# A change to a kernel

A Trainium2 kernel in Tile for eight cores. Each change is traced through the code before it is run; then its result is given, and at the end why.

## The reference

~~~python
import numpy as np
import jax
import jax.numpy as jnp
def _softmax(x, axis=-1):
    return jax.nn.softmax(x, axis=axis)
def _gelu(x):
    return jax.nn.gelu(x, approximate=True)
def _silu(x):
    return jax.nn.silu(x)
def _sigmoid(x):
    return jax.nn.sigmoid(x)
def _layernorm(x, axis=-1, eps=1e-05):
    m = jnp.mean(x, axis=axis, keepdims=True)
    v = jnp.var(x, axis=axis, keepdims=True)
    return (x - m) / jnp.sqrt(v + eps)
def _scatter_add(tgt, idx, src, axis=0):
    return tgt.at[idx].add(src)
def _segment_sum(src, seg, n):
    return jax.ops.segment_sum(src, seg, n)
kernel_name = 'mk_adaln_d1_jaxref_r8_92bda3'
def setup_float32(seed: int=0):
    np.random.seed(seed)
    _w = jnp.asarray
    def _L0_attn_setup():
        import jax, jax.numpy as jnp
        import numpy as np
        import math
        N_HEADS = 16
        def _rope_tables(seq_len, head_dim):
            pos = jnp.arange(seq_len, dtype=jnp.float32)
            freqs = jnp.exp(jnp.arange(0, head_dim, 2, dtype=jnp.float32) * (-math.log(10000.0) / head_dim))
            angles = pos[:, None] * freqs[None, :]
            cos_emb = jnp.zeros((seq_len, head_dim), jnp.float32).at[:, 0::2].set(jnp.cos(angles))
            sin_emb = jnp.zeros((seq_len, head_dim), jnp.float32).at[:, 1::2].set(jnp.sin(angles))
            return (cos_emb, sin_emb)
        key = jax.random.key(0)
        ks = jax.random.split(key, 5)
        B, S, D = (2, 256, 128)
        scale = 1.0 / math.sqrt(D)
        return {'x': jax.random.normal(ks[0], (B, S, D), jnp.float32), 'Wq': jax.random.normal(ks[1], (D, D), jnp.float32) * scale, 'Wk': jax.random.normal(ks[2], (D, D), jnp.float32) * scale, 'Wv': jax.random.normal(ks[3], (D, D), jnp.float32) * scale, 'Wo': jax.random.normal(ks[4], (D, D), jnp.float32) * scale}
    _L0_attn_in = _L0_attn_setup()
    def _L0_ffn_setup():
        import jax, jax.numpy as jnp
        import numpy as np
        B, T, D, E, H, K = (2, 256, 128, 8, 512, 2)
        key = jax.random.key(0)
        ks = jax.random.split(key, 8)
        s = 0.02
        return {'x': jax.random.normal(ks[0], (B, T, D), jnp.float32), 'rw1': jax.random.normal(ks[1], (D, D), jnp.float32) * s, 'rb1': jnp.zeros((D,), jnp.float32), 'rw2': jax.random.normal(ks[2], (D, E), jnp.float32) * s, 'rb2': jnp.zeros((E,), jnp.float32), 'we1': jax.random.normal(ks[3], (E, D, H), jnp.float32) * s, 'be1': jnp.zeros((E, H), jnp.float32), 'we2': jax.random.normal(ks[4], (E, H, D), jnp.float32) * s, 'be2': jnp.zeros((E, D), jnp.float32)}
    _L0_ffn_in = _L0_ffn_setup()
    _L0_c = _w((lambda *s: np.random.randn(*s).astype(np.float32) * 0.05)(4, 128))
    _L0_wmod = _w((lambda *s: np.random.randn(*s).astype(np.float32) * 0.05)(128, 6 * 128) * 128 ** (-0.5))
    _d = {'L0_attn_x': _L0_attn_in['x'], 'L0_attn_Wq': _L0_attn_in['Wq'], 'L0_attn_Wk': _L0_attn_in['Wk'], 'L0_attn_Wv': _L0_attn_in['Wv'], 'L0_attn_Wo': _L0_attn_in['Wo'], 'L0_ffn_rw1': _L0_ffn_in['rw1'], 'L0_ffn_rb1': _L0_ffn_in['rb1'], 'L0_ffn_rw2': _L0_ffn_in['rw2'], 'L0_ffn_rb2': _L0_ffn_in['rb2'], 'L0_ffn_we1': _L0_ffn_in['we1'], 'L0_ffn_be1': _L0_ffn_in['be1'], 'L0_ffn_we2': _L0_ffn_in['we2'], 'L0_ffn_be2': _L0_ffn_in['be2'], 'L0_c': _L0_c, 'L0_wmod': _L0_wmod}
    _x0 = _d['L0_attn_x']
    _d['L0_attn_x'] = jax.random.normal(jax.random.fold_in(jax.random.key(0), 1), (4, 1024, 128), dtype=_x0.dtype)
    del _x0
    return _d
def reference_float32(L0_attn_x, L0_attn_Wq, L0_attn_Wk, L0_attn_Wv, L0_attn_Wo, L0_ffn_rw1, L0_ffn_rb1, L0_ffn_rw2, L0_ffn_rb2, L0_ffn_we1, L0_ffn_be1, L0_ffn_we2, L0_ffn_be2, L0_c, L0_wmod):
    def _L0_attn_ref(x, Wq, Wk, Wv, Wo):
        import jax, jax.numpy as jnp
        import numpy as np
        import math
        N_HEADS = 16
        def _rope_tables(seq_len, head_dim):
            pos = jnp.arange(seq_len, dtype=jnp.float32)
            freqs = jnp.exp(jnp.arange(0, head_dim, 2, dtype=jnp.float32) * (-math.log(10000.0) / head_dim))
            angles = pos[:, None] * freqs[None, :]
            cos_emb = jnp.zeros((seq_len, head_dim), jnp.float32).at[:, 0::2].set(jnp.cos(angles))
            sin_emb = jnp.zeros((seq_len, head_dim), jnp.float32).at[:, 1::2].set(jnp.sin(angles))
            return (cos_emb, sin_emb)
        B, S, D = x.shape
        H = N_HEADS
        hd = D // H
        q = (x @ Wq.T).reshape(B, S, H, hd)
        k = (x @ Wk.T).reshape(B, S, H, hd)
        v = (x @ Wv.T).reshape(B, S, H, hd)
        cos_emb, sin_emb = _rope_tables(S, hd)
        cos = cos_emb[None, :, None, :]
        sin = sin_emb[None, :, None, :]
        q = q * cos - jnp.roll(q, 1, axis=-1) * sin
        k = k * cos - jnp.roll(k, 1, axis=-1) * sin
        q = q.transpose(0, 2, 1, 3)
        k = k.transpose(0, 2, 1, 3)
        v = v.transpose(0, 2, 1, 3)
        scores = jnp.einsum('bhqd,bhkd->bhqk', q, k) / math.sqrt(hd)
        attn = jax.nn.softmax(scores, axis=-1)
        ctx = jnp.einsum('bhqk,bhkd->bhqd', attn, v)
        ctx = ctx.transpose(0, 2, 1, 3).reshape(B, S, D)
        return ctx @ Wo.T
    def _L0_ffn_ref(x, rw1, rb1, rw2, rb2, we1, be1, we2, be2):
        import jax, jax.numpy as jnp
        import numpy as np
        B, T, D, E, H, K = (2, 256, 128, 8, 512, 2)
        b, t, d = x.shape
        xt = x.reshape(b * t, d)
        n = xt.shape[0]
        logits = jax.nn.silu(xt @ rw1 + rb1) @ rw2 + rb2
        _, idx = jax.lax.top_k(logits, K)
        mask = jnp.zeros((n, E), bool).at[jnp.arange(n)[:, None], idx].set(True)
        w = jax.nn.softmax(jnp.where(mask, logits, -jnp.inf), axis=1)
        h = jax.nn.silu(jnp.einsum('nd,edh->enh', xt, we1) + be1[:, None, :])
        eo = jnp.einsum('enh,ehd->end', h, we2) + be2[:, None, :]
        y = xt + jnp.einsum('ne,end->nd', w, eo)
        return y.reshape(b, t, d)
    x = L0_attn_x
    mod = (_silu(L0_c) @ L0_wmod).reshape(L0_c.shape[0], 6, 1, -1)
    sa, ca, ga, sb, cb, gb = (mod[:, 0], mod[:, 1], mod[:, 2], mod[:, 3], mod[:, 4], mod[:, 5])
    ga = (2 * (ga >= 0) - 1) * jnp.maximum(jnp.abs(ga), 0.25)
    gb = (2 * (gb >= 0) - 1) * jnp.maximum(jnp.abs(gb), 0.25)
    h = _layernorm(x, axis=-1) * (1 + ca) + sa
    x = x + ga * _L0_attn_ref(h, L0_attn_Wq, L0_attn_Wk, L0_attn_Wv, L0_attn_Wo)
    h = _layernorm(x, axis=-1) * (1 + cb) + sb
    x = x + gb * _L0_ffn_ref(h, L0_ffn_rw1, L0_ffn_rb1, L0_ffn_rw2, L0_ffn_rb2, L0_ffn_we1, L0_ffn_be1, L0_ffn_we2, L0_ffn_be2)
    return x
_drawn_inputs = setup_float32
def setup_float32(seed=0):
    import zlib
    import numpy as np
    out = dict(_drawn_inputs(seed))
    spreads = {'L0_ffn_rb1': (0.0, 0.8),
     'L0_ffn_rb2': (0.0, 0.396),
     'L0_ffn_be1': (0.0, 0.8),
     'L0_ffn_be2': (0.0, 2.0)}
    factors = {'L0_attn_Wq': 6.361,
     'L0_attn_Wk': 6.312,
     'L0_attn_Wv': 4.394,
     'L0_attn_Wo': 4.568,
     'L0_ffn_rw1': 5.123,
     'L0_ffn_rw2': 5.31,
     'L0_ffn_we1': 6.286,
     'L0_ffn_we2': 5.646}
    for name, (base, spread) in spreads.items():
        noise = np.random.default_rng([zlib.crc32(name.encode()), seed]).standard_normal(out[name].shape)
        drawn = base * np.exp(spread * noise) if base else spread * noise
        out[name] = jnp.asarray(drawn.astype(out[name].dtype))
    for name, factor in factors.items():
        out[name] = (out[name] * factor).astype(out[name].dtype)
    return out
def setup_inputs():
    return {k: jnp.asarray(v).astype(jnp.bfloat16) for k, v in setup_float32(0).items()}
def reference(**inputs):
    out = reference_float32(**{k: v.astype(jnp.float32) for k, v in inputs.items()})
    return jax.tree.map(lambda v: v.astype(jnp.bfloat16), out)
~~~

## The kernel

This version passes the check below. Parts that the changes do not touch are left out, as marked.

~~~python
import math
from collections import deque
from contextlib import ExitStack
import numpy as np
import concourse.bass as bass
from concourse import mybir
F32 = mybir.dt.float32
F32R = mybir.dt.float32r
BF = mybir.dt.bfloat16
AF = mybir.ActivationFunctionType
OP = mybir.AluOpType
AX = mybir.AxisListType
PSUM = bass.MemoryType.PSUM
ET = mybir.EngineType
D = 128
NT = 8
NQ = 4
NH = 16
# ... lines 19 to 26 stand in the diff
def _rope_table():
    pos = np.arange(1024, dtype=np.float32)
    fr = np.exp(np.arange(0, HD, 2, dtype=np.float32) * np.float32(-math.log(10000.0) / HD)).astype(np.float32)
    ang = (pos[:, None] * fr[None, :]).astype(np.float32)
# ... lines 31 to 40 left out
def kernel(tc, ins, outs):
# ... lines 42 to 45 left out
    const_d = nc.inline_tensor(_const_table(), name="const_table")
    own0 = (nc.sync.partition_id() % 2) * 512
    own_t = (nc.gpsimd.partition_id() % 2) * 4
    with ExitStack() as es:
        cst = es.enter_context(tc.sbuf_pool(name="cst", bufs=1))
        wrk = es.enter_context(tc.sbuf_pool(name="wrk", bufs=2))
        pex = es.enter_context(tc.tile_pool(name="pex", bufs=3, space=PSUM))
        pmx = es.enter_context(tc.tile_pool(name="pmx", bufs=2, space=PSUM))
        pms = es.enter_context(tc.tile_pool(name="pms", bufs=1, space=PSUM))
        es.enter_context(tc.manual_schedule(engines={ET.PE, ET.DVE, ET.Activation, ET.Pool}))
        def ex1(shape=(128, 512), dt=F32):
            return pex.tile(list(shape), dt, tag="ex", name="ex")
        def mx2():
            return pmx.tile([128, 2, 512], F32, tag="mx", name="mx")
        def ms1(shape, dt=F32):
            return pms.tile(list(shape), dt, tag="ms", name="ms")
        def rows(t, n):
            return t.rearrange("(t p) d -> p t d", p=128)
        xt = cst.tile([128, NT, 128], BF, name="xt")
# ... lines 65 to 75 left out
        tab = cst.tile([128, NT, 8], F32, name="tab")
        tabq = cst.tile([128, NQ, 8], F32, name="tabq")
# ... lines 78 to 81 left out
        xq = cst.tile([128, NQ, 128], BF, name="xq")
# ... lines 83 to 92 left out
        be2b = cst.tile([1, NE, 128], BF, name="be2b")
        nc.sync.dma_start(out=be2b[:], in_=ins["L0_ffn_be2"][:, :].rearrange("(o e) d -> o e d", o=1))
        nc.sync.dma_start(out=xq[:], in_=rows(x[0, bass.ds(own0, 512), :], 4))
        we1 = cst.tile([128, NE, 512], BF, name="we1")
        we2 = cst.tile([128, NE, 4, 128], BF, name="we2")
        for e in range(0, NE, 4):
            nc.sync.dma_start(out=we2[:, e:e + 4], in_=ins["L0_ffn_we2"][e:e + 4].rearrange("e (b p) d -> p (e b) d", p=128).rearrange("p (e b) d -> p e b d", b=4))
        for e0 in (0, 4):
            nc.sync.dma_start(out=we1[:, e0:e0 + 4, :], in_=ins["L0_ffn_we1"][e0:e0 + 4].rearrange("e d h -> d e h"))
        idf, maskE, maskO, epsc, nhalf = cf[:, 0:128], cf[:, 128:129], cf[:, 129:130], cf[:, 130:131], cf[:, 131:132]
# ... lines 103 to 115 stand in the diff
        onesb = cst.tile([1, 2, 128], BF, name="onesb")
        nc.gpsimd.memset(onesb[:, 0, :], 2.0)
        nc.gpsimd.memset(onesb[:, 1, :], 1.0)
        idb = cst.tile([128, 128], BF, name="idb")
        sc = cst.tile([128, 2], F32, name="sc")
        sch = cst.tile([128, 2], BF, name="sch")
        nc.scalar.activation(sc[:, 0:1], cb[:], AF.Tanh, scale=0.5)
        nc.scalar.activation(warm[:, 0:1], warm[:, 1:2], AF.Sqrt)
        nc.vector.tensor_copy(idb[:], idf)
        nc.vector.tensor_scalar(sc[:, 0:1], sc[:, 0:1], 1.0, 0.5, OP.add, OP.mult)
        nc.vector.tensor_tensor(sc[:, 1:2], sc[:, 0:1], cb[:], OP.mult)
        st = cst.tile([128, NT, 6], F32, name="st")
        mv = cst.tile([128, NT, 2], F32, name="mv")
        rs = cst.tile([128, NT], F32, name="rs")
        def stats(t4):
            for t in range(4 * t4, 4 * t4 + 4):
                nc.vector.bn_stats(st[:, t, :], xt[:, t, :])
            for t in range(4 * t4, 4 * t4 + 4):
                nc.vector.bn_aggr(mv[:, t, :], st[:, t, :])
            nc.scalar.activation(rs[:, 4 * t4:4 * t4 + 4], mv[:, 4 * t4:4 * t4 + 4, 1], AF.Sqrt, bias=epsc)
        stats(0)
        nc.vector.tensor_copy(sch[:, 0:1], sc[:, 1:2])
        nc.vector.reciprocal(rs[:, 0:4], rs[:, 0:4])
# ... lines 139 to 141 left out
        sa, ca1, sb, cb1 = mod[:, 0:1], mod[:, 1:2], mod[:, 3:4], mod[:, 4:5]
# ... lines 143 to 157 left out
        wps = ex1([128, 3, 128], BF)
        for i in range(3):
            nc.tensor.transpose(wps[:, i, :], wqkv[:, i, :], idb[:])
        nc.scalar.copy(W[:, 0:64], wps[:, 0, 0::2])
        nc.scalar.copy(W[:, 64:192], wps[:, 1, :])
        nc.scalar.mul(W[:, 192:256], wps[:, 2, 0::2], 1.0 / math.sqrt(HD))
        nc.vector.tensor_copy(mod[:], mps[:])
        nc.vector.tensor_scalar(mod[:, 1:5:3], mod[:, 1:5:3], 1.0, None, OP.add)
        transpose_h(0, xh0)
        stats(1)
        nc.vector.reciprocal(rs[:, 4:8], rs[:, 4:8])
        xh1 = [make_xh(t, nc.gpsimd if t == 7 else nc.vector) for t in range(4, 8)]
        kr = cst.tile([128, NT, NH, 8], F32, name="kr")
        qr = cst.tile([128, NQ, NH, 8], F32, name="qr")
        def kv(t4):
            pr = mx2()
            prv = pr[:].rearrange("p a (t c) -> p (a t) c", t=2)
            for i in range(4):
                nc.tensor.matmul(prv[:, i, 0:192], lhsT=hT[:, 4 * t4 + i, :], rhs=W[:, 0:192], start=True, stop=True)
            return prv
        def rope(src, dst, tb, t0):
            s4 = slice(t0, t0 + 4)
# ... lines 180 to 185 stand in the diff
        def spin(n):
            for _ in range(n):
                nc.tensor.matmul(wm[:], lhsT=idb[:], rhs=xt[:, 0:4, :].rearrange("p t d -> p (t d)"), start=True, stop=True)
        p0 = kv(0)
        transpose_h(1, xh1)
# ... lines 191 to 196 stand in the diff
        spin(3)
        pq = ex1([128, 4, 64])
        for i in range(4):
# ... lines 200 to 209 stand in the diff
            if g == 0:
                vcopy(p1, 1)
            nc.scalar.copy(QN[:, g, :, :, 0:8], qr[:, :, hs, :])
            nc.gpsimd.tensor_copy(KN[:, g, :, :, 16:24], kr[:, :, hs, :])
            nc.gpsimd.tensor_copy(QN[:, g, :, :, 8:16], qr[:, :, hs, :])
        def split_b(g, eng):
# ... lines 216 to 250 stand in the diff
        gbcb, gbsb = gm[:, 4:5], gm[:, 5:6]
        woT = cst.tile([128, 128], BF, name="woT")
        wos = cst.tile([128, 128], BF, name="wos")
# ... lines 254 to 258 left out
        GB = cst.tile([128, 3, 128], F32, name="GB")
        w2s = cst.tile([128, NE, 4, 128], BF, name="w2s")
        be2s = cst.tile([1, NE, 128], BF, name="be2s")
        be1T = pk[:, 0:32]
        rb1 = pk[:, 32:33]
        def gates():
            g2, m2 = gm[:, 0:2], mod[:, 2:6:3]
            nc.vector.tensor_scalar(gm[:, 2:4], m2, 0.0, 2.0, OP.is_ge, OP.mult)
            nc.vector.scalar_tensor_tensor(g2, m2, -1.0, m2, OP.mult, OP.max)
            nc.vector.tensor_scalar(g2, g2, 0.25, None, OP.max)
            nc.vector.scalar_tensor_tensor(g2, gm[:, 2:4], -1.0, g2, OP.add, OP.mult)
        def gates_pool():
            nc.gpsimd.tensor_tensor(gbcb, gb, cb1, OP.mult)
            nc.gpsimd.tensor_tensor(gbsb, gb, sb, OP.mult)
            nc.gpsimd.tensor_scalar(wos[:], wo[:], ga, None, OP.mult)
            for i, s in enumerate((gb, gbcb, gbsb)):
                nc.gpsimd.tensor_scalar(dg[:, i, :], idf, s, None, OP.mult)
            nc.gpsimd.tensor_copy(rw1[:], rw1b[:])
            nc.gpsimd.tensor_scalar(rw2[:], rw2b[:], 0.5, None, OP.mult)
            nc.gpsimd.tensor_copy(rb2[:], rb2b[:])
# ... lines 279 to 295 stand in the diff
                nc.gpsimd.tensor_tensor(be2s[:], be2b[:], GB[0:1, 0, :].unsqueeze(1).to_broadcast([1, NE, 128]), OP.mult)
        ctx = cst.tile([128, NQ, NH, 8], BF, name="ctx")
        x1 = cst.tile([128, NQ, 128], F32, name="x1")
        h2T = cst.tile([128, 512], F32, name="h2T")
        h2b = cst.tile([128, 512], BF, name="h2b")
        wts = cst.tile([128, NQ, 8], F32, name="wts")
        acc = cst.tile([128, NQ, 128], F32, name="acc")
        acc2 = cst.tile([128, NQ, 128], F32, name="acc2")
        fin = cst.tile([128, NQ, 128], BF, name="fin")
# ... lines 305 to 317 stand in the diff
            def s2():
                ap_ = ps()
                nc.tensor.matmul(ap_, lhsT=idb[:], rhs=xq[:, qt, :], start=True, stop=False)
# ... lines 321 to 327 stand in the diff
                nc.vector.bn_stats(st2[:, 0:6], d["x1"])
                nc.vector.bn_aggr(st2[:, 6:8], st2[:, 0:6])
                r2 = wrk.tile([128, 2], F32, tag="r2", name="r2")
                nc.gpsimd.tensor_scalar(r2[:, 0:1], st2[:, 7:8], EPS, None, OP.add)
                nc.gpsimd.tensor_tensor(r2[:, 1:2], r2[:, 0:1], nhalf, OP.pow)
                if tail:
                    nc.vector.tensor_copy(x1[:, qt, :], d["x1"])
                d["st2"], d["r2"] = st2, r2
            def s3a():
                d["xh2"] = wrk.tile([128, 128], F32, tag="xh2", name="xh2")
                nc.vector.tensor_scalar(d["xh2"][:], x1[:, qt, :], d["st2"][:, 6:7], d["r2"][:, 1:2], OP.subtract, OP.mult)
            def s3():
                hp = ps()
                nc.tensor.transpose(hp, d["xh2"][:], idf)
                if tail:
# ... lines 343 to 349 stand in the diff
                nc.gpsimd.tensor_tensor(acc[:, qt, :], x1[:, qt, :], GB[:, 2, :], OP.add)
                nc.gpsimd.tensor_tensor(acc[:, qt, :], acc[:, qt, :], t1[:], OP.add)
            def s4():
                zp = ps()
                nc.tensor.matmul(zp, lhsT=rw1[:], rhs=h2T[:, q0:q0 + 128], start=True, stop=True)
# ... lines 355 to 364 stand in the diff
                nc.vector.scalar_tensor_tensor(d["sz"][:], d["th"][:], 1.0, d["zb"][:], OP.add, OP.mult)
            def s5():
                lp = ps()[:, 0:8]
                nc.tensor.matmul(lp, lhsT=d["sz"][:], rhs=rw2[:], start=True, stop=False)
                nc.tensor.matmul(lp, lhsT=ones[0:1, :], rhs=rb2[:], start=False, stop=True)
                d["lg"] = wrk.tile([128, 8], F32, tag="lg", name="lg")
                cp_(d["lg"][:], lp)
            def s6():
                lg = d["lg"]
                tm = wrk.tile([128, 10], F32, tag="tm", name="tm")
                nc.vector.max(tm[:, 0:8], lg[:])
                nc.vector.tensor_scalar(tm[:, 8:9], tm[:, 0:1], tm[:, 1:2], -0.5, OP.add, OP.mult)
                d["tm"] = tm
            def s6b():
# ... lines 379 to 385 stand in the diff
        def down(hS, hsl, qt, e4, parts=1, pool=ex1):
            d = {}
            def mm(e_lo, e_hi):
# ... lines 389 to 395 stand in the diff
                        nc.tensor.matmul(dn[:, ei, :], lhsT=hS[:, 4 * e4 + ei, b, hsl], rhs=w2s[:, 4 * e4 + ei, b, :], start=False, stop=(b == 3), skip_group_check=True)
            def comb():
                dn = d["dn"]
                for ei in range(4):
                    e = 4 * e4 + ei
                    w = wts[:, qt, e:e + 1]
                    if e == 1:
                        nc.vector.tensor_scalar(acc2[:, qt, :], dn[:, ei, :], w, None, OP.mult)
                    else:
                        a = (acc, acc2)[e % 2][:, qt, :]
                        nc.vector.scalar_tensor_tensor(a, dn[:, ei, :], w, a, OP.mult, OP.add)
                if e4 == 1:
                    nc.vector.tensor_tensor(fin[:, qt, :], acc[:, qt, :], acc2[:, qt, :], OP.add)
            r = [lambda a=a: mm(a, a + 4 // parts) for a in range(0, 4, 4 // parts)]
            r.append(comb)
            return r
        every = cst.tile([128, NQ, 8, 128], BF, name="every")
        ov = out[:, :, :].rearrange("b (r t p) d -> p t (b r) d", p=128, t=4)
        def gather(q0, n):
            for qt in range(q0, q0 + n):
                with tc.collective(replica_groups=[list(range(8))], shared_outs=[every[:, qt]], sems=1) as cc:
                    (recv,) = cc.sems
                    cc.remote_dma_broadcast_einops(every[:, qt], fin[:, qt, :], remote_sem=recv, repeat="R p f -> S p R f")
# ... lines 419 to 503 stand in the diff
            if part != 1:
                nc.tensor.matmul(dst, lhsT=pack[:], rhs=idb[:, 4 * e:4 * e + 4].unsqueeze(2).to_broadcast([128, 4, 128]), start=True, stop=False, skip_group_check=True)
            if part != 0:
                for b in range(4):
                    nc.tensor.matmul(dst[:, b * 128:(b + 1) * 128], lhsT=we1[:, e, b * 128:(b + 1) * 128], rhs=h2b[:, q0:q0 + 128], start=False, stop=(b == 3), skip_group_check=True)
# ... lines 509 to 625 stand in the diff
        store(2, nc.sync)
        store(3, nc.scalar)
~~~

## The check

Each version is built for the chip and then run in the instruction-level simulator with its race detector on. The run must end, and the outputs must be finite and agree with the reference within bounds. A version can fail by a data race, a semaphore race, a deadlock, NaN or inf, wrong values, a read of memory that it has not written, or a refusal by the build. The simulator fills memory that was never written with NaN and refuses most reads of bytes that still belong to an earlier tile. Tile gives a tile its slot at its first write; tiles of one tag take their slots in the order in which the code first writes them, while other ready work may be reordered; a deadlock over slots is found when the kernel is built.

## Change 1, to the kernel above

~~~diff
--- before.py
+++ after.py
@@ -19,8 +19,9 @@
 HD = 8
 NE = 8
 EPS = 1e-5
-ORDER = (0, 2, 1, 3)
-LEAD = 5
+SHIFT = 64.0
+NB = 64
+PVD = 2
 def input_shard_spec():
     b = ("core_a", "core_b")
     return {"L0_attn_x": (b, None, None), "L0_c": (b, None)}
@@ -103,13 +104,16 @@
         V = cst.tile([128, NT, NH, 9], BF, name="V")
         KN = cst.tile([128, 4, NT, 4, 32], BF, name="KN")
         QN = cst.tile([128, 4, NQ, 4, 32], BF, name="QN")
+        KCN = cst.tile([128, 4, 640], BF, name="KCN")
         warm = cst.tile([128, 2], F32, name="warm")
         nc.vector.memset(warm[:], 1.0)
         nc.scalar.activation(warm[:, 0:1], warm[:, 1:2], AF.Exp)
         for g in range(4):
-            nc.vector.memset(KN[:, g, :, :, 24:32], 0.0)
-            nc.vector.memset(KN[:, g, :, :, 24:25], -1.0)
-            nc.vector.memset(QN[:, g, :, :, 24:32], 0.0)
+            nc.gpsimd.memset(KN[:, g, :, :, 24:32], 0.0)
+            nc.gpsimd.memset(KN[:, g, :, :, 24:27], -1.0)
+            nc.gpsimd.memset(QN[:, g, :, :, 24:32], 0.0)
+            nc.gpsimd.memset(QN[:, g, :, :, 26:27], SHIFT)
+            nc.gpsimd.memset(KCN[:, g], 0.0)
         nc.vector.memset(V[:, :, :, 8:9], 1.0)
         ones = cst.tile([128, 128], F32, name="ones")
         nc.gpsimd.memset(ones[:], 1.0)
@@ -180,6 +184,14 @@
             for o in (0, 4):
                 cs = tb[:, s4, o:o + 4].unsqueeze(2).to_broadcast([128, 4, NH, 4])
                 nc.vector.tensor_tensor(dst[:, s4, :, o:o + 4], src.rearrange("p t (h i) -> p t h i", i=4), cs, OP.mult)
+        ksq = cst.tile([128, NT, 64], F32, name="ksq")
+        n2 = cst.tile([128, NT, NH], F32, name="n2")
+        nmax = cst.tile([128, NH], F32, name="nmax")
+        msk = cst.tile([128, NT, NH], F32, name="msk")
+        def knorm(prv, t4):
+            s4 = slice(4 * t4, 4 * t4 + 4)
+            nc.scalar.activation(ksq[:, s4, :], prv[:, :, 0:64], AF.Square)
+            nc.vector.tensor_reduce(n2[:, s4, :].rearrange("p t h -> p (t h)"), ksq[:, s4, :].rearrange("p t (h i) -> p (t h) i", i=4), AX.X, OP.add)
         def vcopy(prv, t4):
             nc.scalar.copy(V[:, 4 * t4:4 * t4 + 4, :, 0:8], prv[:, :, 64:192].rearrange("p t (h i) -> p t h i", i=8))
         wm = ms1([128, 512])
@@ -191,6 +203,7 @@
         vcopy(p0, 0)
         nc.scalar.activation(warm[:, 0:1], warm[:, 1:2], AF.Exp)
         rope(p0[:, :, 0:64], kr, tab, 0)
+        knorm(p0, 0)
         hQ = cst.tile([128, NQ, 128], F32R, name="hQ")
         nc.gpsimd.tensor_copy(hQ[:], hT[:, bass.ds(own_t, 4), :])
         p1 = kv(1)
@@ -200,10 +213,17 @@
             nc.tensor.matmul(pq[:, i, :], lhsT=hQ[:, i, :], rhs=W[:, 192:256], start=True, stop=True)
         spin(3)
         rope(p1[:, :, 0:64], kr, tab, 4)
+        knorm(p1, 1)
         rope(pq[:], qr, tabq, 0)
+        nc.vector.tensor_reduce(nmax[:], n2[:].rearrange("p t h -> p h t"), AX.X, OP.max)
+        nc.vector.tensor_tensor(msk[:], n2[:], nmax[:].unsqueeze(1).to_broadcast([128, NT, NH]), OP.is_equal)
         KT = cst.tile([128, 4, 1024], BF, name="KT")
-        QE = cst.tile([128, 4, 512], BF, name="QE")
-        QO = cst.tile([128, 4, 512], BF, name="QO")
+        KCT = cst.tile([128, 4, 4, 128], BF, name="KCT")
+        QT0 = cst.tile([128, 4, 512], BF, name="QT0")
+        QM = cst.tile([128, 16, 2, 128], BF, name="QM")
+        mask2 = cst.tile([128, 2, 128], F32, name="mask2")
+        nc.gpsimd.tensor_scalar(mask2[:, 0, :], ones[:], maskE, None, OP.mult)
+        nc.gpsimd.tensor_scalar(mask2[:, 1, :], ones[:], maskO, None, OP.mult)
         def split_a(g):
             hs = slice(4 * g, 4 * g + 4)
             nc.scalar.copy(KN[:, g, :, :, 0:8], kr[:, :, hs, :])
@@ -216,35 +236,55 @@
             hs = slice(4 * g, 4 * g + 4)
             eng.tensor_tensor(KN[:, g, :, :, 8:16], kr[:, :, hs, :], KN[:, g, :, :, 0:8], OP.subtract)
             eng.tensor_tensor(QN[:, g, :, :, 16:24], qr[:, :, hs, :], QN[:, g, :, :, 0:8], OP.subtract)
+        def cand(g):
+            hs = slice(4 * g, 4 * g + 4)
+            kc = wrk.tile([128, NT, 4, 8], F32, tag="kc", name="kc")
+            nc.vector.tensor_tensor(kc[:], kr[:, :, hs, :], msk[:, :, hs].unsqueeze(3).to_broadcast([128, NT, 4, 8]), OP.mult)
+            with nc.allow_low_precision(reason="one term of the eight is not zero"):
+                nc.vector.tensor_reduce(KCN[:, g].rearrange("p (h r) -> p h r", r=160)[:, :, 0:8], kc[:].rearrange("p t h i -> p h i t"), AX.X, OP.add)
+        def trans_c(g):
+            kp = ex1([128, 4, 128], BF)
+            for h in range(4):
+                nc.tensor.transpose(kp[:, h, :], KCN[:, g, h * 128:(h + 1) * 128], idb[:])
+            nc.vector.tensor_copy(KCT[:, g], kp[:])
         def trans_q(g):
             qp = ex1([128, NQ, 128], BF)
             for t in range(NQ):
                 nc.tensor.transpose(qp[:, t, :], QN[:, g, t].rearrange("p h r -> p (h r)"), idb[:])
-            if g == 0:
-                nc.vector.tensor_scalar(QE[:, g, :], qp[:].rearrange("p t k -> p (t k)"), maskE, None, OP.mult)
-                nc.vector.tensor_scalar(QO[:, g, :], qp[:].rearrange("p t k -> p (t k)"), maskO, None, OP.mult)
-            else:
-                nc.scalar.mul(QE[:, g, :], qp[:].rearrange("p t k -> p (t k)"), maskE)
-                nc.scalar.mul(QO[:, g, :], qp[:].rearrange("p t k -> p (t k)"), maskO)
+            nc.vector.tensor_copy(QT0[:, g, :], qp[:].rearrange("p t k -> p (t k)"))
         def trans_k(g):
             if g == 0:
                 for a in range(2):
                     kp = ex1([128, 4, 128], BF)
                     for t in range(4):
                         nc.tensor.transpose(kp[:, t, :], KN[:, g, 4 * a + t].rearrange("p h r -> p (h r)"), idb[:])
-                    (nc.vector.tensor_copy, nc.scalar.copy)[a](KT[:, g, 512 * a:512 * a + 512], kp[:].rearrange("p t k -> p (t k)"))
+                    nc.scalar.copy(KT[:, g, 512 * a:512 * a + 512], kp[:].rearrange("p t k -> p (t k)"))
                 return
             kp = ex1([128, NT, 128], BF)
             for t in range(NT):
                 nc.tensor.transpose(kp[:, t, :], KN[:, g, t].rearrange("p h r -> p (h r)"), idb[:])
-            nc.scalar.copy(KT[:, g, :], kp[:].rearrange("p t k -> p (t k)"))
+            nc.vector.tensor_copy(KT[:, g, :], kp[:].rearrange("p t k -> p (t k)"))
+        def est_a(u):
+            qt, g = divmod(u, 4)
+            e = ex1([128, 4, 128])
+            nc.tensor.matmul(e[:].rearrange("p h k -> p (h k)"), lhsT=QT0[:, g, qt * 128:(qt + 1) * 128], rhs=KCT[:, g].rearrange("p h k -> p (h k)"), start=True, stop=True)
+            nc.vector.tensor_reduce(QN[:, g, qt, :, 24], e[:], AX.X, OP.max)
+        def est_b(u):
+            qt, g = divmod(u, 4)
+            qp = ex1([128, 128], BF)
+            nc.tensor.transpose(qp[:], QN[:, g, qt].rearrange("p h r -> p (h r)"), idb[:])
+            nc.vector.tensor_tensor(QM[:, u], qp[:].unsqueeze(1).to_broadcast([128, 2, 128]), mask2[:], OP.mult)
         split_a(0)
         split_b(0, nc.vector)
+        cand(0)
+        trans_q(0)
+        trans_c(0)
+        est_a(0)
         trans_k(0)
-        trans_q(0)
-        spin(2)
+        est_b(0)
         split_a(1)
         split_b(1, nc.gpsimd)
+        cand(1)
         pk = cst.tile([128, 33], F32, name="pk")
         gm = cst.tile([128, 6], F32, name="gm")
         ga, gb = gm[:, 0:1], gm[:, 1:2]
@@ -279,17 +319,17 @@
         def pk_t():
             pkp = ex1([128, 33], BF)
             nc.tensor.transpose(pkp[:], pack[0:33, :], idb[0:33, 0:33])
-            nc.scalar.copy(pk[:], pkp[:])
+            nc.vector.tensor_copy(pk[:], pkp[:])
             nc.gpsimd.tensor_scalar(rb1h[:], rb1, 0.5, None, OP.mult)
             nc.gpsimd.memset(pack[32:33, :], 0.0)
         def wo_t():
             wop = ex1([128, 128], BF)
             nc.tensor.transpose(wop[:], wos[:], idb[:])
-            nc.scalar.copy(woT[:], wop[:])
+            nc.vector.tensor_copy(woT[:], wop[:])
         def gb_rows():
             gp = ex1([128, 384])
             nc.tensor.matmul(gp[:], lhsT=ones[:], rhs=dg[:].rearrange("p a b -> p (a b)"), start=True, stop=True)
-            nc.scalar.copy(GB[:].rearrange("p a b -> p (a b)"), gp[:])
+            nc.vector.tensor_copy(GB[:].rearrange("p a b -> p (a b)"), gp[:])
         def w2_scale(e):
             nc.gpsimd.tensor_tensor(w2s[:, e], we2[:, e], GB[:, 0, :].unsqueeze(1).to_broadcast([128, 4, 128]), OP.mult)
             if e == NE - 1:
@@ -305,13 +345,12 @@
         def post(qt, tail=False):
             q0 = qt * 128
             d = {}
-            veng = nc.vector if tail else nc.scalar
             def ps(dt=F32):
-                return (ms1 if tail else ex1)([128, 128])[:]
+                return ex1([128, 128])[:]
             def cp_(dst, src):
-                (nc.vector.tensor_copy if tail else nc.scalar.copy)(dst, src)
+                nc.vector.tensor_copy(dst, src)
             def s1():
-                cp = (ms1 if tail else ex1)([128, 128], BF)[:]
+                cp = ex1([128, 128], BF)[:]
                 nc.tensor.transpose(cp, ctx[:, qt].rearrange("p h i -> p (h i)"), idb[:])
                 d["cT"] = wrk.tile([128, 128], BF, tag="cT", name="cT")
                 cp_(d["cT"][:], cp)
@@ -321,7 +360,7 @@
                 nc.tensor.matmul(ap_, lhsT=d["cT"][:], rhs=woT[:], start=False, stop=True)
                 d["x1"] = ap_
                 if not tail:
-                    nc.scalar.copy(x1[:, qt, :], ap_)
+                    nc.vector.tensor_copy(x1[:, qt, :], ap_)
                     d["x1"] = x1[:, qt, :]
             def s2b():
                 st2 = wrk.tile([128, 8], F32, tag="st2", name="st2")
@@ -343,7 +382,7 @@
                     nc.scalar.activation(h2b[:, q0:q0 + 128], hp, AF.Identity, bias=sb, scale=cb1)
                     nc.vector.tensor_scalar(h2T[:, q0:q0 + 128], hp, cb1, sb, OP.mult, OP.add)
                 else:
-                    nc.scalar.activation(h2T[:, q0:q0 + 128], hp, AF.Identity, bias=sb, scale=cb1)
+                    nc.vector.tensor_scalar(h2T[:, q0:q0 + 128], hp, cb1, sb, OP.mult, OP.add)
                     nc.gpsimd.tensor_copy(h2b[:, q0:q0 + 128], h2T[:, q0:q0 + 128])
                 t1 = wrk.tile([128, 128], F32, tag="t1", name="t1")
                 nc.gpsimd.tensor_tensor(t1[:], d["xh2"][:], GB[:, 1, :], OP.mult)
@@ -355,10 +394,7 @@
                 th = wrk.tile([128, 128], F32, tag="th", name="th")
                 nc.scalar.activation(th[:], zp, AF.Tanh, bias=rb1h[:], scale=0.5)
                 zb = wrk.tile([128, 128], F32, tag="zb", name="zb")
-                if tail:
-                    nc.vector.tensor_scalar(zb[:], zp, rb1, None, OP.add)
-                else:
-                    nc.scalar.activation(zb[:], zp, AF.Identity, bias=rb1)
+                nc.vector.tensor_scalar(zb[:], zp, rb1, None, OP.add)
                 d["th"], d["zb"] = th, zb
             def s5a():
                 d["sz"] = wrk.tile([128, 128], F32, tag="sz", name="sz")
@@ -379,7 +415,7 @@
                 d["ew"] = wrk.tile([128, 8], F32, tag="ew", name="ew")
                 nc.scalar.activation(d["ew"][:], d["lg"][:], AF.Tanh, bias=d["tm"][:, 8:9])
                 d["em"] = wrk.tile([128, 8], F32, tag="em", name="em")
-                nc.vector.tensor_scalar(d["em"][:], d["lg"][:], d["tm"][:, 1:2], 0.25 if qt < 2 else 0.5, OP.is_ge, OP.mult)
+                nc.vector.tensor_scalar(d["em"][:], d["lg"][:], d["tm"][:, 1:2], 0.25, OP.is_ge, OP.mult)
             def s7():
                 nc.vector.scalar_tensor_tensor(wts[:, qt, :], d["ew"][:], 1.0, d["em"][:], OP.add, OP.mult)
             return [s1, s2, s2b, s3a, s3, s4, s5a, s5, s6, s6b, s7]
@@ -389,7 +425,7 @@
                 if e_lo == 0:
                     d["dn"] = pool([128, 4, 128])
                     dn = d["dn"]
-                    nc.tensor.matmul(dn[:].rearrange("p e d -> p (e d)"), lhsT=onesb[:, qt // 2, :], rhs=be2s[:, 4 * e4:4 * e4 + 4, :].rearrange("p e d -> p (e d)"), start=True, stop=False, skip_group_check=True)
+                    nc.tensor.matmul(dn[:].rearrange("p e d -> p (e d)"), lhsT=onesb[:, 0, :], rhs=be2s[:, 4 * e4:4 * e4 + 4, :].rearrange("p e d -> p (e d)"), start=True, stop=False, skip_group_check=True)
                 dn = d["dn"]
                 for ei in range(e_lo, e_hi):
                     for b in range(4):
@@ -419,85 +455,85 @@
                     cc.wait_inc(recv, 16, acquire=[every[:, qt]])
         def store(qt, eng):
             eng.dma_start(out=ov[:, qt], in_=every[:, qt])
-        heads = [(u, j) for u in range(16) for j in ORDER]
-        mrow = cst.tile([128, 64], BF, name="mrow")
-        sst = {"blk": 0, "mx": None}
-        def s_step():
-            i = sst["blk"]
-            if i >= 128:
-                return
-            sst["blk"] += 1
-            h, hf = divmod(i, 2)
-            u, j = heads[h]
+        ctb = ms1([128, 512])
+        rlall = cst.tile([128, 64], F32, name="rlall")
+        Ps = {}
+        def t_block(i):
+            u, kb = divmod(i, 4)
+            g = u % 4
+            mx = mx2()
+            for k in range(2):
+                for a in range(2):
+                    r = slice(64 * a, 64 * a + 64)
+                    k0 = (2 * kb + k) * 128
+                    nc.tensor.matmul(mx[:, a, 256 * k:256 * k + 256], lhsT=KT[r, g, k0:k0 + 128], rhs=QM[r, u].rearrange("p b q -> p (b q)"), start=True, stop=True)
+            P = wrk.tile([128, 2, 2, 2, 128], BF, tag="P", name="P", bufs=6)
+            nc.scalar.activation(P[:].rearrange("p a k b q -> p (a k b q)"), mx[:].rearrange("p a t -> p (a t)"), AF.Exp)
+            Ps[i] = P
+        def pv(i):
+            u, kb = divmod(i, 4)
             qt, g = divmod(u, 4)
-            if hf == 0:
-                sst["mx"] = mx2()
-            mx = sst["mx"]
-            r = slice(64 * (j // 2), 64 * (j // 2) + 64)
-            Q = QE if j % 2 == 0 else QO
-            nc.tensor.matmul(mx[:, hf, :], lhsT=Q[r, g, qt * 128:(qt + 1) * 128], rhs=KT[r, g, hf * 512:(hf + 1) * 512], start=True, stop=True)
-            if hf == 1:
-                nc.vector.tensor_reduce(mrow[:, h:h + 1], mx[:].rearrange("p a k -> p (a k)"), AX.X, OP.max)
-                row = 32 * j + 24
-                nc.sync.dma_start(out=Q[row:row + 1, g, qt * 128:(qt + 1) * 128], in_=mrow[:, h:h + 1])
-        Ps = {}
-        cts = {}
-        def keep_warm(dst, start):
-            nc.tensor.matmul(dst, lhsT=idb[:], rhs=KT[:, 0, 0:448], start=start, stop=True, skip_group_check=True)
-        def t_mm(dst, h, hf, kt):
-            u, j = heads[h]
+            c0 = 36 * (u % 2)
+            ct = ctb[:, c0:c0 + 36].rearrange("p (a b) -> p a b", a=4)
+            nc.tensor.matmul(ctb[:, 72:512], lhsT=idb[:], rhs=KT[:, 0, 0:440], start=True, stop=True, skip_group_check=True)
+            P = Ps.pop(i)
+            for k in range(2):
+                for j in range(4):
+                    a, b = divmod(j, 2)
+                    nc.tensor.matmul(ct[:, j, :], lhsT=P[:, a, k, b, :], rhs=V[:, 2 * kb + k, 4 * g + j, :], start=(kb == 0 and k == 0 and j == 0), stop=(kb == 3 and k == 1), skip_group_check=True)
+            if kb == 3:
+                rl = rlall[:, 4 * u:4 * u + 4]
+                nc.vector.reciprocal(rl, ct[:, :, 8])
+                nc.vector.tensor_tensor(ctx[:, qt, 4 * g:4 * g + 4, :], ct[:, :, 0:8], rl.unsqueeze(2).to_broadcast([128, 4, 8]), OP.mult)
+        flag = cst.tile([1, 1], mybir.dt.int32, name="flag")
+        def check():
+            lo = wrk.tile([128, 4], F32, tag="lo", name="lo")
+            nc.vector.tensor_reduce(lo[:, 0:1], rlall[:], AX.X, OP.min)
+            nc.vector.tensor_reduce(lo[:, 1:2], rlall[:], AX.X, OP.max)
+            nc.vector.tensor_scalar(lo[:, 2:3], lo[:, 0:1], 1e-30, None, OP.is_lt)
+            nc.vector.scalar_tensor_tensor(lo[:, 3:4], lo[:, 1:2], 1e29, lo[:, 2:3], OP.is_gt, OP.add)
+            fp = ex1([1, 1])
+            nc.tensor.matmul(fp[:], lhsT=lo[:, 3:4], rhs=ones[:, 0:1], start=True, stop=True)
+            nc.vector.tensor_scalar(flag[:], fp[:], 0.5, None, OP.is_gt)
+        def true_max(u):
             qt, g = divmod(u, 4)
-            r = slice(64 * (j // 2), 64 * (j // 2) + 64)
-            Q = QE if j % 2 == 0 else QO
-            k0 = (4 * hf + kt) * 128
-            nc.tensor.matmul(dst, lhsT=KT[r, g, k0:k0 + 128], rhs=Q[r, g, qt * 128:(qt + 1) * 128], start=True, stop=True)
-        def t_step(i):
-            h, hf = divmod(i, 2)
-            ex = ex1([128, 4, 128])
-            for kt in range(4):
-                t_mm(ex[:, kt, :], h, hf, kt)
-            P = wrk.tile([128, 4, 128], BF, tag="P", name="P", bufs=14)
-            nc.scalar.activation(P[:].rearrange("p t q -> p (t q)"), ex[:].rearrange("p t q -> p (t q)"), AF.Exp)
-            Ps[i] = P[:]
-        def t_pair(h, hf):
-            ex = mx2()
-            exv = ex[:].rearrange("p a (t q) -> p a t q", q=128)
-            for kt in range(4):
-                for a in range(2):
-                    t_mm(exv[:, a, kt, :], h + a, hf, kt)
-            P = wrk.tile([128, 2, 4, 128], BF, tag="P2", name="P2", bufs=8)
-            nc.scalar.activation(P[:].rearrange("p a t q -> p (a t q)"), ex[:].rearrange("p a t -> p (a t)"), AF.Exp)
-            for a in range(2):
-                Ps[2 * (h + a) + hf] = P[:, a]
-        def pv(i0):
-            u = i0 // 8
-            qt, g = divmod(u, 4)
-            if i0 % 8 == 0:
-                cts[u] = ms1([128, 512])
-            ct = cts[u][:, 0:36].rearrange("p (a b) -> p a b", a=4)
-            keep_warm(cts[u][:, 64:512], i0 % 8 == 0)
-            for i in range(i0, i0 + 4):
-                h, hf = divmod(i, 2)
-                j = heads[h][1]
-                P = Ps.pop(i)
-                for kt in range(4):
-                    nc.tensor.matmul(ct[:, j, :], lhsT=P[:, kt, :], rhs=V[:, 4 * hf + kt, 4 * g + j, :], start=(i % 8 == 0 and kt == 0), stop=(hf == 1 and kt == 3), skip_group_check=True)
-            if i0 % 8 == 4:
-                rl = wrk.tile([128, 4], F32, tag="rl", name="rl")
-                nc.vector.reciprocal(rl[:], ct[:, :, 8])
-                nc.vector.tensor_tensor(ctx[:, qt, 4 * g:4 * g + 4, :], ct[:, :, 0:8], rl[:].unsqueeze(2).to_broadcast([128, 4, 8]), OP.mult)
+            for j in range(4):
+                a, b = divmod(j, 2)
+                r = slice(64 * a, 64 * a + 64)
+                mx = mx2()
+                for hf in range(2):
+                    nc.tensor.matmul(mx[:, hf, :], lhsT=QM[r, u, b, :], rhs=KT[r, g, hf * 512:(hf + 1) * 512], start=True, stop=True)
+                nc.vector.tensor_reduce(QN[:, g, qt, j, 25:26], mx[:].rearrange("p a k -> p (a k)"), AX.X, OP.max)
+            est_b(u)
         gates()
-        lead = {2: lambda: trans_k(1), 4: lambda: trans_q(1), 5: lambda: (split_a(2), split_b(2, nc.gpsimd)),
-                8: lambda: trans_k(2), 9: lambda: trans_q(2)}
-        for k in range(2 * LEAD):
-            s_step()
-            if k in lead:
-                lead[k]()
         def nop():
             pass
         bg = deque()
-        fg = deque([lambda: (split_a(3), split_b(3, nc.gpsimd), gates_pool()), nop, pk_t, nop, lambda: trans_k(3), lambda: trans_q(3), nop, nop, nop, nop, nop, nop, gb_rows, wo_t]
-                   + [lambda e=e: w2_scale(e) for e in range(NE)])
+        def prep(g):
+            split_a(g)
+            split_b(g, nc.gpsimd)
+            cand(g)
+        plan = {}
+        def at(i, *fs):
+            plan.setdefault(i, []).extend(fs)
+        at(0, lambda: trans_q(1), lambda: trans_c(1), lambda: prep(2))
+        at(1, lambda: est_a(1), lambda: trans_k(1))
+        at(2, lambda: est_b(1), lambda: prep(3))
+        at(3, lambda: trans_q(2), lambda: trans_c(2))
+        at(4, lambda: est_a(2), lambda: trans_k(2))
+        at(5, lambda: est_b(2))
+        at(6, lambda: trans_q(3), lambda: trans_c(3))
+        at(7, lambda: est_a(3))
+        at(8, lambda: trans_k(3))
+        at(9, lambda: est_b(3), gates_pool)
+        for u in range(4, 16):
+            at(4 * u - 7, lambda u=u: est_a(u))
+            at(4 * u - 5, lambda u=u: est_b(u))
+        at(10, pk_t)
+        at(12, gb_rows)
+        at(14, wo_t)
+        for e in range(NE):
+            at(16 + e, lambda e=e: w2_scale(e))
         hS1 = {qt: cst.tile([128, NE, 4, 128], BF, name="hS%d" % qt) for qt in range(NQ)}
         def up_mm(dst, qt, e, part=2):
             q0 = qt * 128
@@ -509,117 +545,68 @@
         def up(qt, e):
             ex = ex1()
             up_mm(ex[:], qt, e)
-            nc.scalar.activation(hS1[qt][:, e].rearrange("p b t -> p (b t)"), ex[:], AF.Silu)
-        def up_mid(qt, e):
-            ex = ex1()
-            up_mm(ex[:], qt, e)
             th = wrk.tile([128, 512], F32, tag="uth", name="uth", bufs=3)
             nc.scalar.activation(th[:], ex[:], AF.Tanh, scale=0.5)
-            dst = hS1[qt][:, e].rearrange("p b t -> p (b t)")
-            if e % 2:
-                nc.vector.scalar_tensor_tensor(dst, th[:], 1.0, ex[:], OP.add, OP.mult)
-            else:
-                xs = wrk.tile([128, 512], F32, tag="uxs", name="uxs", bufs=3)
-                nc.scalar.copy(xs[:], ex[:])
-                nc.gpsimd.tensor_tensor(th[:], th[:], xs[:], OP.mult)
-                nc.gpsimd.tensor_tensor(dst, th[:], xs[:], OP.add)
-        def moe_mid(qt):
-            d0, d1 = (down(hS1[qt], slice(0, 128), qt, k, 2) for k in range(2))
-            u = [lambda e=e: up_mid(qt, e) for e in range(NE)]
-            return u[0:5] + d0 + u[5:] + [nop] + d1 + [lambda: gather(qt, 1)]
-        NS = 128
-        pvd = 6
-        next_pv = 0
+            nc.vector.scalar_tensor_tensor(hS1[qt][:, e].rearrange("p b t -> p (b t)"), th[:], 1.0, ex[:], OP.add, OP.mult)
+        def moe(qt, parts=2):
+            d0, d1 = (down(hS1[qt], slice(0, 128), qt, k, parts) for k in range(2))
+            u = [lambda e=e: up(qt, e) for e in range(NE)]
+            return u[0:5] + d0 + u[5:] + d1
         mq = deque()
-        late = False
-        i = 0
-        def run_bg(n=1):
-            for _ in range(n):
-                if bg:
-                    st_ = bg.popleft()
-                    if st_:
-                        st_()
-        def run_pv():
-            nonlocal next_pv
-            pv(next_pv)
-            next_pv += 4
-            if next_pv % 32 == 0 and next_pv < NS:
-                q_ = next_pv // 32 - 1
-                p_ = post(q_)
-                bg.extend([None] + p_[0:3] + [None] + p_[3:] + [lambda: mq.extend(moe_mid(q_)) if q_ < 2 else None])
-        while i < NS:
-            if sst["blk"] >= 128 and i % 4 == 0:
-                if not late:
-                    late = True
-                for hf in range(2):
-                    t_pair(i // 2, hf)
-                    if next_pv <= i - 4:
-                        run_pv()
-                    if mq:
-                        mq.popleft()()
-                    run_bg()
-                i += 4
-                continue
-            s_step()
-            t_step(i)
-            if i - pvd >= next_pv + 3:
-                run_pv()
-                if mq:
-                    mq.popleft()()
-            elif fg and i < 40:
-                fg.popleft()()
-            elif i % 2 == 0:
-                run_bg()
-            i += 1
+        def run_bg():
+            if bg:
+                f = bg.popleft()
+                if f:
+                    f()
+        def after(i):
+            pv(i)
+            if i % 16 == 15 and i < NB - 1:
+                qt = i // 16
+                p_ = post(qt)
+                bg.extend([None] + p_[0:3] + [None] + p_[3:] + [lambda: mq.extend(moe(qt))])
+        for i in range(NB):
+            t_block(i)
+            if i >= PVD:
+                after(i - PVD)
+            for f in plan.get(i, ()):
+                f()
+            run_bg()
+            if mq:
+                mq.popleft()()
+        for i in range(NB - PVD, NB):
+            after(i)
         while bg:
             run_bg()
-        def dn1(qt, e4):
-            for f in down(hS1[qt], slice(0, 128), qt, e4):
-                f()
-        while next_pv < NS - 4:
-            run_pv()
+        p3 = post(3, True)
+        for f in p3:
+            f()
+            if mq:
+                mq.popleft()()
+        check()
+        m3 = moe(3, 1)
+        for f in m3[0:5] + m3[7:10]:
+            if mq:
+                mq.popleft()()
+            f()
         while mq:
             mq.popleft()()
-        up(2, 0)
-        up(2, 1)
-        run_pv()
-        s1, s2, s2b, s3a, s3, s4, s5a, s5, s6, s6b, s7 = post(3, True)
-        up(2, 2)
-        s1()
-        up(2, 3)
-        s2()
-        s2b()
-        up(2, 4)
-        pre = [mx2(), mx2()]
-        for e in range(2):
-            up_mm(pre[0][:, e, :], 3, e, 0)
-        s3a()
-        s3()
-        up(2, 5)
-        for e in range(2):
-            up_mm(pre[1][:, e, :], 3, 2 + e, 0)
-        up(2, 6)
-        up(2, 7)
-        s4()
-        for k in range(2):
-            for e in range(2):
-                up_mm(pre[k][:, e, :], 3, 2 * k + e, 1)
-            nc.scalar.activation(hS1[3][:, 2 * k:2 * k + 2].rearrange("p e b t -> p (e b t)"), pre[k][:].rearrange("p a t -> p (a t)"), AF.Silu)
-            if k == 0:
-                s5a()
-        s5()
-        s6()
-        up(3, 4)
-        s6b()
-        s7()
-        up(3, 5)
-        dn1(2, 0)
-        up(3, 6)
-        up(3, 7)
-        dn1(2, 1)
-        gather(2, 1)
-        dn1(3, 0)
-        dn1(3, 1)
+        bad = nc.values_load(flag[0:1, 0:1], engines=(ET.PE, ET.DVE, ET.Activation, ET.Pool), min_val=0, max_val=1)
+        with tc.If(bad > 0):
+            for u in range(16):
+                true_max(u)
+            for i in range(NB):
+                t_block(i)
+                pv(i)
+            for qt in range(NQ):
+                for f in post(qt):
+                    f()
+                m = moe(qt, 1)
+                for f in m if qt < 3 else m[0:5] + m[7:10]:
+                    f()
+        for qt in range(3):
+            gather(qt, 1)
+        for f in m3[5:7] + m3[10:12]:
+            f()
         gather(3, 1)
         store(0, nc.sync)
         store(1, nc.sync)
~~~

### Trace

1. The diff in order.
 - Constants: `SHIFT`, `NB`, `PVD` replace `ORDER`, `LEAD`.
 - Setup: new `KCN`; the Pool engine now does the memsets. KN columns 24:27 are -1, QN column 26 is 64.
 - New `knorm`, `n2`, `nmax`, `msk`; new SBUF tiles `KCT`, `QT0`, `QM`, `mask2`.
 - New `cand`, `trans_c`, `est_a`, `est_b`. PSUM tag "ex" is used; `QE`/`QO` go.
 - Several copies move from ScalarE to VectorE; the tail of `post` uses "ex" in place of "ms".
 - The 0.25 factor and `onesb[:, 0, :]` now serve every `qt`.
 - The attention loop is rewritten: `t_block` (tag "mx"), `pv` into one lasting `ctb` (tag "ms"), `rlall`, `check`, `true_max`, a `plan` table.
 - A `tc.If` branch recomputes the attention loop, `post` and most of the expert steps; the gathers move behind it.

2. Are the new columns written before they are read? KCN is memset over all 640 columns per g. `cand` writes the r=160 view at columns 0:8 of each h, so 0, 160, 320, 480. `trans_c` slices h*128, so the data sits at offset 32h inside block h: 160-128=32, 320-256=64, 480-384=96. Those are the rows where QT0 holds head h's bf16 query, so the estimate matmul multiplies matching rows. Columns 512:640 are never read. QN columns 24:32 are zeroed before `est_a` writes column 24, and KN 24:27 carries the three -1 factors. The data fits.

3. Could `t_block` collide two row tiles in one PSUM bank? The destination is `mx[:, a, 256 * k:256 * k + 256]`. mx is [128, 2, 512] fp32, so a selects the bank. Rows 0:64 (a=0) go to bank 0 and rows 64:128 (a=1) to bank 1. Each matmul has 256 columns, two per bank, 512 in all. P's order a k b q equals that layout. No collision.

4. PSUM space and slots: "ex" 3 banks, "mx" 2x2=4, "ms" 1, total 8. `ctb` is the last "ms" tile; the printed `wm` has its last `spin(3)` before `ctb` is first written, and the `ms1` uses of the tail are gone. A `down` with two parts keeps one "ex" slot over mm, mm, comb; an `up` takes one and a `post` stage one. That is three of three, and none of them waits for a later one to be released. No cycle appears in the printed lines.

5. Scaling of the experts: `up` now stores (tanh+1)*x, twice the silu. The weight becomes 0.25*(tanh+1), half the former 0.5, and the bias row uses 2.0 to match. Consistent for all four `qt`. `est_b` and `up` each read one PSUM input and one SBUF input on VectorE, which is legal. `cand`'s bf16 add stands under `allow_low_precision`.

6. Now `pv`. The accumulator is `ct`, columns c0:c0+36 of `ctb`, c0 = 0 or 36. Each call does first
 `nc.tensor.matmul(ctb[:, 72:512], lhsT=idb[:], rhs=KT[:, 0, 0:440], start=True, stop=True, skip_group_check=True)`
and then eight matmuls with `start=(kb == 0 and k == 0 and j == 0)`.
The removed code had `keep_warm(cts[u][:, 64:512], i0 % 8 == 0)`, so its warming matmul carried start only when a unit began. Question: does the new start=True, issued in every call, touch the open group in columns 0:72?
The Trainium skill's PSUM page states that a matmul with `first_mm` clears the written-bits over the whole 2 KiB bank on the quadrants it writes, whichever bytes it covers, and that a later matmul without it overwrites where the bit is clear. `ctb` is 512 fp32, exactly one bank, and the warming matmul writes all 128 partitions, so every quadrant.

7. Run by hand for u=0.
 - i=0, kb=0: warming clears the bank. k=0, j=0 starts and clears again; j=1..3 find clear bits and overwrite; k=1 adds. Columns 0:36 hold keys 0..255.
 - i=1, kb=1: the warming matmul clears the bits of 0:36. k=0 has start False with clear bits, so it overwrites; the sum of keys 0..255 is lost. k=1 adds. Columns hold keys 256..511.
 - i=2: the same, keys 512..767.
 - i=3, kb=3: the same, keys 768..1023. Then `reciprocal` and the product form ctx from these 256 keys alone.
 u=1 uses c0=36 and u=15 (i=60..63) repeats the pattern. Matmuls complete in program order on TensorE, so every schedule gives this.

8. Does another reading of the clear save the sum? Suppose start cleared only the bits of its own output columns. Then u=2 returns to c0=0 with start only on j=0; j=1..3 would add onto unit 0's result, as `ctb` is never renewed. That is also wrong. The same sequence with one start per unit stood in the earlier code, which depends on the bank-wide clear for j=1..3.

9. Does `check` or the branch repair it? Both numerator columns 0:8 and denominator column 8 lose the same blocks, so ctx is a softmax over the last quarter of the keys. Where the last quarter lies far below the estimate, the sum falls below about 1e-29 and `flag` becomes 1. The branch then calls `true_max`, `t_block` and the same `pv(i)`, with the same warming start. The result is again 256 keys of 1024.

10. Could non-finite values be met first? With the shift of 64, a query whose last quarter lies some 40 below the estimate gives a zero sum, an infinite reciprocal and NaN in ctx in the first pass. The scaled Wq and Wk make such queries plausible. The branch rewrites ctx, x1, h2T, wts and acc before the gathers, so the first pass's NaN need not reach an output. In the branch itself the gap would have to be near 90 to 100, which is rare. This stays a possibility beside the certain loss.

11. Weighing. Layout of candidates, bank use, slots and the expert scaling close. The certain fault on every schedule is the repeated start=True of the warming matmul, which discards three of four key blocks from numerator and denominator. The attention weights are sharp, so dropping 768 keys changes the result far beyond rounding, and no error is raised. The forecast is finite wrong values, with NaN from empty sums as the next possibility.

Verdict before the run: it gives wrong values (chance of passing: 4 in 100).

### Result

The version produced NaN or inf.

~~~text
concourse.bass_interp.WorkerFailure: Worker process crashed during simulation: 1 (exit code 1), 2 (exit code 1), 3 (exit code 1), 4 (exit code 1), 5 (exit code 1), 6 (exit code 1), 7 (exit code 1), 8 (exit code 1)
Worker 1 raised bass_rust.NonfiniteError: rlall_395 has 1064 nonfinite elements, 25.9765625%
(The other workers' errors are in this exception's `raised`, and on stderr.)
~~~

## Trying a fix

Steps 6, 7 and 10 found it. `rl` broadcast to [128, 4, 8] has 4096 elements, and 1064 of them are 25.9765625%: 133 of the 512 reciprocals in `rlall`. Their quarter sums were zero. The warming matmul must carry start only at `kb == 0`.

~~~diff
--- before.py
+++ after.py
@@ -476,5 +476,5 @@
             c0 = 36 * (u % 2)
             ct = ctb[:, c0:c0 + 36].rearrange("p (a b) -> p a b", a=4)
-            nc.tensor.matmul(ctb[:, 72:512], lhsT=idb[:], rhs=KT[:, 0, 0:440], start=True, stop=True, skip_group_check=True)
+            nc.tensor.matmul(ctb[:, 72:512], lhsT=idb[:], rhs=KT[:, 0, 0:440], start=(kb == 0), stop=True, skip_group_check=True)
             P = Ps.pop(i)
             for k in range(2):
~~~

The bank's bits are now cleared only in a unit's first call, so all 1024 keys are summed. The candidate key keeps the sum near exp(-64) or more, hence finite reciprocals. Columns 72:512 merely gather finite, unused values. What the early stop hid remains: a true score some 152 above the estimate would overflow Exp, and the branch, the late gathers and the left-out lines have not yet been reached. These weigh less than the clear cure. Chance of passing: 77 in 100.

The patched version passed the check.

The run confirms that start at `kb == 0` alone cures the fault; no chip ran the patched version. No overlap and no part of the change is given up. It does not show whether the branch ran. "Their quarter sums were zero" is unproven: a positive sum below about 2.9e-39 also overflows. The 512 reciprocals are those of one unit, `rlall[:, 4 * u:4 * u + 4]`; `rlall` as a whole holds 8192. "Must" is too strong: `start=False` in every call after the first would spare the group too. Nor were all left-out lines unreached: those that set up the attention had already run.

## Why change 1 failed

The deciding rule is the Trainium skill's PSUM page: a matmul with start clears the written-bits of the whole bank in its quadrants, not just of its own columns. Before the change, `i0 % 8 == 0` let the filler start only before anything of the unit was accumulated. A chip would be harmed too: by the same rule it loses three of four key blocks, and the branch's `pv` repeats the loss.

The trace in hindsight. Steps 6 and 7 reached the cause; steps 10 and 11 went wrong in ranking its symptom. Step 10 names "an infinite reciprocal" in the first pass, then sets it aside because the branch rewrites `ctx` before the gathers. But `rlall` is written and read in the first pass, before `flag` is even loaded, and the run stopped there. Step 11 put the wrong output first, although it can only be met at the end of a run that stops earlier.

Step 10's gap of some 40 is larger than an exactly zero sum needs: `P` is `BF`, whose smallest positive value is about 9.2e-41, so a gap of about 29 already rounds every term to zero. The reciprocal can overflow from a gap near 25, where a single key makes up the sum, since 1/x exceeds fp32 for x below about 2.9e-39. That was not worked out, and it makes non-finite entries far likelier.

Step 8's "one start per unit" is inexact: the earlier unit had two, `keep_warm(cts[u][:, 64:512], i0 % 8 == 0)` and the first `ct` matmul, both before anything was accumulated. The patched version has the same two.

To carry over. When any other matmul writes the PSUM bank and a quadrant of an accumulation group, check that its `start` is never true between the group's first and last matmul. If partial sums are lost from a softmax denominator with a fixed shift, work out whether its reciprocal overflows before ranking wrong values first.
